# A change to a kernel

A Trainium2 kernel in raw Bass. Each change is traced through the code before it is run; then its result is given, and at the end why.

## The inputs

From the reference program:

~~~python
kernel_name = 'mk_perceiver_d1_seqx_r4_7b1e54'
~~~

The reference program's inputs, by name, type and shape:

~~~text
x: float32 [32, 32, 256]
ctx_1024: float32 [32, 257, 256]
mask_1x1xSxS2_ik1: int32 [1, 1, 32, 257]
L0_xattn_Wq: float32 [256, 256]
L0_xattn_bq: float32 [256]
L0_xattn_Wk: float32 [256, 256]
L0_xattn_bk: float32 [256]
L0_xattn_Wv: float32 [256, 256]
L0_xattn_bv: float32 [256]
L0_xattn_Wo: float32 [256, 256]
L0_xattn_bo: float32 [256]
L0_attn_W_Q: float32 [256, 256]
L0_attn_W_K: float32 [256, 256]
L0_attn_W_V: float32 [256, 256]
L0_attn_W_O: float32 [256, 256]
L0_ffn_router_w: float32 [256, 8]
L0_ffn_w0_kernel: float32 [8, 256, 1368]
L0_ffn_w1_kernel: float32 [8, 256, 1368]
L0_ffn_wo_kernel: float32 [8, 1368, 256]
~~~

## The kernel

This version passes the check below. Parts that the changes do not touch are left out, as marked.

~~~python
from contextlib import ExitStack
import concourse.bass as bass
from concourse import mybir
F32 = mybir.dt.float32
F32R = mybir.dt.float32r
I32 = mybir.dt.int32
ALU = mybir.AluOpType
ACT = mybir.ActivationFunctionType
X = mybir.AxisListType.X
P = 128
B, S, D = 32, 32, 256
SC = 257
NH, DH = 16, 16
KH = D // P
BT = P // S
TT = B // BT
HG = P // S
G = NH // HG
E, CAP = 8, 32
HF = 1368
HT = -(-HF // P)
SL = TT * CAP
WF = 3
SP_ = SL // P
EPS = 1e-5
RW, RH = 4, 3
EQ = 4
NT = EQ * HT
MASKED = -1e20
NC_ = 128 + 128 + 16 + 8 + 8 + 32 + 4 + 8 + 8 + 256
def constants():
    import numpy as np
    p = np.arange(P)
    ident = np.eye(P)
    before = (p[:, None] < p[None, :])
    freq = np.float32(10000.0) ** (np.float32(-2.0) * np.arange(DH // 2, dtype=np.float32) / np.float32(DH))
    angle = (p % S).astype(np.float32)[:, None] * freq
    cos, sin = np.cos(angle), np.sin(angle)
    causal = np.where(np.arange(S)[None, :] <= (p % S)[:, None], 0.0, -1e30)
    block = (p % 64)[:, None] // DH == np.arange(HG)
    expert = np.broadcast_to(np.arange(E) - E, (P, E))
    first_slot = np.broadcast_to(CAP * np.arange(E), (P, E))
    slot = np.broadcast_to(np.arange(E * CAP), (P, E * CAP))
    parts = [ident, before, np.repeat(cos, 2, 1), sin, -sin, causal, block, expert, first_slot, slot]
    table = np.concatenate([np.asarray(t, np.float32) for t in parts], 1)
    assert table.shape == (P, NC_)
    return table
def build(nc, x, ctx_in, mask, weights, xbq, xbk, xbv, xbo, router, w0, w1, wo, table, out):
    with ExitStack() as stack:
        program(nc, stack, x, ctx_in, mask, weights, xbq, xbk, xbv, xbo, router, w0, w1, wo, table, out)
def program(nc, stack, x, ctx_in, mask, weights, xbq, xbk, xbv, xbo, router, w0, w1, wo, table, out):
    def sb(name, shape, dt=F32, scope=stack):
        return scope.enter_context(nc.sbuf_tensor(name, shape, dt))
    def f(ap):
        return ap.bitcast(F32)
    tab = sb("tab", [P, NC_])
    at = [0]
    def column(n):
        at[0] += n
        return tab[:, at[0] - n:at[0]]
    ident, before = column(P), column(P)
    cos16, sin8, nsin8 = column(DH), column(DH // 2), column(DH // 2)
    causal, block, expert_no, first_slot, slot_no = column(S), column(HG), column(E), column(E), column(E * CAP)
    ones = sb("ones", [P, P])
    half = sb("half", [P, TT])
    WT_hi = sb("WT_hi", [P, 8, KH, D], F32R)
    WT_lo = sb("WT_lo", [P, 8, KH, D], F32R)
    x_sb = sb("x_sb", [P, TT, D])
    stat_all = sb("stat_all", [P, TT, NH, 2])
    crossed = ExitStack()
    O_all = sb("O_all", [P, TT, D], scope=crossed)
    VL_all = sb("VL_all", [P, TT, D], scope=crossed)
    crossed.close()
    y_hi, y_lo = sb("y_hi", [P, TT, D], F32R), sb("y_lo", [P, TT, D], F32R)
    bias_col = sb("bias_col", [P, 3 * KH])
    bq_col, bk_col, bv_col = (bias_col[:, KH * i:KH * i + KH] for i in range(3))
    bo_row = sb("bo_row", [P, D])
    router_sb = sb("router_sb", [P, KH, E])
    C_all = sb("C_all", [P, TT, E * CAP])
    XT_hi = sb("XT_hi", [P, KH, E, SL], F32R)
    XT_lo = sb("XT_lo", [P, KH, E, SL], F32R)
    early = ExitStack()
    mask_i = sb("mask_i", [P, SC], I32, early)
    mask_add = sb("mask_add", [P, SC], scope=early)
    QT = sb("QT", [P, KH, TT * P], scope=early)
    KLT = sb("KLT", [P, KH, B], scope=early)
    ctx_raw = sb("ctx_raw", [P, 4, KH, D], scope=early)
    prep = ExitStack()
    bias_raw = sb("bias_raw", [3 * KH, P], scope=prep)
    xn = sb("xn", [P, TT, D], scope=prep)
    bn = sb("bn", [P, TT, 6], scope=prep)
    mv = sb("mv", [P, TT, 2], scope=prep)
    rstd = sb("rstd", [P, TT], scope=prep)
    xnT_hi = sb("xnT_hi", [P, KH, TT * P], F32R, prep)
    xnT_lo = sb("xnT_lo", [P, KH, TT * P], F32R, prep)
    last_raw = sb("last_raw", [B, D], scope=prep)
    lastT_hi = sb("lastT_hi", [P, KH, B, S], F32R, prep)
    lastT_lo = sb("lastT_lo", [P, KH, B, S], F32R, prep)
    w_raw = sb("w_raw", [P, 8, KH, D], scope=prep)
    prep.close()
    ctxT_hi = sb("ctxT_hi", [P, 2, KH, 2 * P], F32R, early)
    ctxT_lo = sb("ctxT_lo", [P, 2, KH, 2 * P], F32R, early)
    KT = sb("KT", [P, 2, KH, SC + 1], scope=early)
    V = sb("V", [P, 4, 2, D], scope=early)
    Qb = sb("Qb", [P, 2, KH, HG, S], scope=early)
    Sc = sb("Sc", [P, 2, G, SC + 1], scope=early)
    Pr = sb("Pr", [P, 2, G, SC + 1], scope=early)
    nmax = sb("nmax", [P, 2, G], scope=early)
    PT = sb("PT", [P, 2, 2, G, P], scope=early)
# ... lines 110 to 144 left out
    CT = sb("CT", [P, TT, 2, P])
# ... lines 146 to 149 left out
    Y = sb("Y", [P, TT, 2, D])
    fin = sb("fin", [P, 4, D])
    bank = stack.enter_context(nc.psum_tensor("bank", [P, 8, 512], F32))
    bk = [bank[:, i, :] for i in range(8)]
    names = """const_in x_in bias_in bo_in last_in w_made w_hi w_lo router_in mask_in xbo_done
# ... lines 155 to 163 left out
        r_x_made r_x_kept diag_zero
        split_act split_dve split_pool h_made gelu_done h_done hhi_done hlo_done y_made
        y_read_act y_read_dve ct_made ct_read comb_made fin_done out_done hi2 turns_ve turns_po""".split()
    sm = {n: stack.enter_context(nc.semaphore(n)) for n in names}
    w_in = [stack.enter_context(nc.semaphore(f"w_in{i}")) for i in range(8)]
    ctx_in_sem = [stack.enter_context(nc.semaphore(f"ctx_in{i}")) for i in range(4)]
    CH = [(0, 4), (4, 8), (8, HT)]
    raw_in = [stack.enter_context(nc.semaphore(f"raw_in{i}")) for i in range(len(CH))]
    def width(t):
        return min(P, HF - t * P)
    def product3(pe, dst, a_hi, a_lo, b_hi, b_lo, first, last):
        pe.matmul(dst, a_hi, b_lo, start=first, stop=False)
        pe.matmul(dst, a_lo, b_hi, start=False, stop=False)
        return pe.matmul(dst, a_hi, b_hi, start=False, stop=last)
# ... lines 178 to 180 left out
    def free_slot(eng, n):
        if n >= 8:
            eng.wait_ge(sm["first_act"], n - 7)
            if any(by_dve[:n - 7]):
                eng.wait_ge(sm["first_dve"], sum(by_dve[:n - 7]))
    NS = len(slots)
    RAW_DMAS = [3, 3, 4]
    def split_ready(eng, e, t):
        for c, (t0, t1) in enumerate(CH):
            if t == t0:
                eng.wait_ge(raw_in[c], 16 * RAW_DMAS[c] * (e + 1))
    def exists(n, count):
        return not isinstance(n, int) or 0 <= n < count
    def beyond(n, least):
        return not isinstance(n, int) or n >= least
    def one(n):
        return slice(n, n + 1) if isinstance(n, int) else bass.ds(n, 1)
    def tile_of(array, t):
        return array[:, one(t), :].rearrange("p a n -> p (a n)")
    def halves(ap):
        return ap.rearrange("p (k n) -> p k n", k=KH)
    def front(t):
        return bk[1] if isinstance(t, int) and t == TT - 1 else bk[2]
    def back(t):
        return bk[5] if isinstance(t, int) and t == TT - 1 else bk[6]
    def values_of(t):
        return Vs[:, int(isinstance(t, int) and t == TT - 1)]
    BATCHES = [(0, TT - 2), (TT - 2, TT)]
    def late_weights(j, u):
        return {0: (3, 4), 1: (5, 6), 2: (7,)}.get(u, ()) if isinstance(j, int) and j == 0 else ()
    def pipeline(step):
        def run(eng):
            for j in range(3):
                step(j)
            with eng.Fori(3, TT - 1) as j:
                step(j)
            step(TT - 1)
        return run
    def wait_freed(eng, name, half_, n, ring):
        eng.wait_ge(sm[name], NT * half_ + max(n - ring + 1, 0) + 1)
    def done(half_, n):
        return NT * half_ + n + 2
    block_ = stack.enter_context(nc.Block())
    @block_.sync
    def _(sp):
        def load_weight(i):
            sp.dma_start(w_raw[:, i, :, :], weights[i].rearrange("(o p) n -> p o n", p=P)).then_inc(w_in[i], 16)
        sp.dma_start(tab[:, :], table).then_inc(sm["const_in"], 16)
        for i in range(WF):
            load_weight(i)
        sp.dma_start(last_raw[:, :], ctx_in[:, SC - 1, :]).then_inc(sm["last_in"], 16)
        for i, vec in enumerate((xbq, xbk, xbv)):
            sp.dma_start(bias_raw[KH * i:KH * i + KH, :], vec.rearrange("(k p) -> k p", p=P)).then_inc(sm["bias_in"], 16)
        sp.dma_start(x_sb[:, :, :], x.rearrange("(j b) s d -> (b s) j d", b=BT)).then_inc(sm["x_in"], 16)
        sp.dma_start(bo_row[:, :], xbo.rearrange("(a n) -> a n", a=1).broadcast_to([P, D])).then_inc(sm["bo_in"], 16)
        for h in range(HG):
            sp.dma_start(mask_i[h * S:(h + 1) * S, :], mask[0, 0]).then_inc(sm["mask_in"], 16)
        def load_ctx(j, first):
            for u in range(4):
                b = 4 * j + u
                if not first:
                    sp.wait_ge(sm["ctx_turned"], b - 3)
                src = ctx_in[bass.ds(b, 1), 0:2 * P, :] if not isinstance(b, int) else ctx_in[b:b + 1, 0:2 * P, :]
                sp.dma_start(ctx_raw[:, u, :, :], src.rearrange("a (t p) d -> p (a t) d", p=P)).then_inc(ctx_in_sem[u], 16)
        load_ctx(0, True)
        for i in range(WF, 8):
            load_weight(i)
        sp.dma_start(router_sb[:, :, :], router.rearrange("(k p) e -> p k e", p=P)).then_inc(sm["router_in"], 16)
        with sp.Fori(1, TT) as j:
            load_ctx(j, False)
        def load_expert(e, first):
            for c, (t0, t1) in enumerate(CH):
                if not first:
                    for s in ("split_act", "split_dve", "split_pool"):
                        sp.wait_ge(sm[s], HT * (e - 1) + t1 + 1)
                a, z = t0 * P, min(t1 * P, HF)
                for n, w in enumerate((w0, w1)):
                    src = w[bass.ds(e, 1), :, a:z] if not first else w[e:e + 1, :, a:z]
                    sp.dma_start(raw01[:, n, :, a:z], src.rearrange("a (k p) n -> p (a k) n", p=P)).then_inc(raw_in[c], 16)
                full = z // P * P
                src = wo[bass.ds(e, 1), a:full, :] if not first else wo[e:e + 1, a:full, :]
                sp.dma_start(raw2[:, t0:full // P, :], src.rearrange("a (t p) n -> p (a t) n", p=P)).then_inc(raw_in[c], 16)
                if full < z:
                    src = wo[bass.ds(e, 1), full:z, :] if not first else wo[e:e + 1, full:z, :]
                    sp.dma_start(raw2[0:z - full, HT - 1, :], src.rearrange("a p n -> p (a n)")).then_inc(raw_in[c], 16)
        sp.wait_ge(sm["o_read"], B)
        sp.wait_ge(sm["stats_moved"], B)
        load_expert(0, True)
        with sp.Fori(1, E) as e:
            load_expert(e, False)
        out_v = out.rearrange("(j b) s d -> (b s) j d", b=BT)
        for j in range(TT):
            sp.wait_ge(sm["fin_done"], j + 1)
            sp.dma_start(out_v[:, j, :], fin[:, j % 4, :]).then_inc(sm["out_done"], 16)
        sp.wait_ge(sm["out_done"], 16 * TT)
    @block_.tensor
    def _(pe):
        pe.wait_ge(sm["const_in"], 16)
        for n, (kind, i) in enumerate(slots):
            dst = bk[n % 8]
            free_slot(pe, n)
            if kind == "bias":
                pe.wait_ge(sm["bias_in"], 48)
                last = pe.transpose(dst[:, 0:3 * KH], bias_raw[:, :], ident[0:3 * KH, 0:3 * KH])
            elif kind == "w":
                pe.wait_ge(w_in[i], 16)
                for k in range(KH):
                    for o in range(KH):
                        last = pe.transpose(dst[:, k * D + o * P:k * D + (o + 1) * P],
                                            w_raw[:, i, o, k * P:(k + 1) * P], ident)
            elif kind == "xT":
                pe.wait_ge(sm["ln1_done"], 2 * i + 2)
                for k in range(KH):
                    for j in range(2):
                        last = pe.transpose(dst[:, k * D + j * P:k * D + (j + 1) * P],
                                            xn[:, 2 * i + j, k * P:(k + 1) * P], ident)
            elif kind == "q":
                t, n0 = i // 2, i % 2 * 512
                if i == 0:
                    pe.wait_ge(sm["first_act"], n)
                    pe.wait_ge(sm["first_dve"], sum(by_dve[:n]))
                for k in range(KH):
                    last = product3(pe, dst, WT_hi[:, 0, k, t * P:(t + 1) * P], WT_lo[:, 0, k, t * P:(t + 1) * P],
                                    xnT_hi[:, k, n0:n0 + 512], xnT_lo[:, k, n0:n0 + 512], k == 0, k == KH - 1)
            elif kind == "lastT":
                pe.wait_ge(sm["last_in"], 16)
                for k in range(KH):
                    last = pe.transpose(dst[:, k * B:(k + 1) * B], last_raw[:, k * P:(k + 1) * P], ident[0:B, 0:B])
            elif kind == "kl":
                pe.wait_ge(sm["first_act"], n)
                pe.wait_ge(sm["first_dve"], sum(by_dve[:n]))
                for t in range(KH):
                    for k in range(KH):
                        last = product3(pe, dst[:, t * B:(t + 1) * B], WT_hi[:, 1, k, t * P:(t + 1) * P],
                                        WT_lo[:, 1, k, t * P:(t + 1) * P], lastT_hi[:, k, :, 0], lastT_lo[:, k, :, 0],
# ... lines 316 to 409 left out
        def turn_weight(i):
            pe.wait_ge(w_in[i], 16)
            if i >= WF + 2:
                pe.wait_ge(sm["w_lo"], i - WF - 1)
            for k in range(KH):
                for o in range(KH):
                    last = pe.transpose(bk[(2, 6)[(i - WF) % 2]][:, k * D + o * P:k * D + (o + 1) * P],
                                        w_raw[:, i, o, k * P:(k + 1) * P], ident)
            last.then_inc(sm["w_made"], 1)
# ... lines 419 to 438 left out
        def turn_norm(t):
            if not exists(t, TT):
                return
            pe.wait_ge(sm["b_y"], t + 1)
            for k in range(KH):
                last = pe.transpose(front(t)[:, k * P:(k + 1) * P], y1[:, k * P:(k + 1) * P], ident)
            last.then_inc(sm["b_yT_made"], 1)
# ... lines 446 to 467 left out
        def scores(t, gp, gh):
            if not exists(t, TT):
                return
            if (gp, gh) == (0, 0):
                pe.wait_ge(sm["b_kT"], t + 1)
                pe.wait_ge(sm["b_qT"], t + 1)
            elif (gp, gh) == (1, 0):
                pe.wait_ge(sm["b_s0_made"], t + 1)
            for b in range(BT):
                at_ = ((gp * 2 + gh) * BT + b) * S
                last = pe.matmul(front(t)[:, at_:at_ + S], qTb[64 * gp:64 * gp + 64, gh, b, :, :],
                                 kT[64 * gp:64 * gp + 64, gh, b * S:(b + 1) * S], start=True, stop=True)
            if gh == 1:
                last.then_inc(sm[("b_s0_made", "b_s_made")[gp]], 1)
        def turn_self_probs(t):
            if not exists(t, TT):
                return
            pe.wait_ge(sm["b_exp"], t + 1)
            for g in range(G):
                last = pe.transpose(back(t)[:, g * P:(g + 1) * P], pr2[:, g % 2, g // 2, :, :], ident)
            last.then_inc(sm["b_pT_made"], 1)
        def self_outputs(t, g):
            if not exists(t, TT):
                return
            if g == 0:
                pe.wait_ge(sm["b_pT_act"], t + 1)
                pe.wait_ge(sm["b_pT_dve"], t + 1)
            for h in range(HG):
                c = (g * HG + h) * (DH + 1)
                last = pe.matmul(back(t)[:, c:c + DH + 1], PTd[:, g, h, :, :], values_of(t)[:, g * HG + h, :], start=True, stop=True)
            if g == G - 1:
                last.then_inc(sm["b_o_made"], 1)
        def turn_self(t):
            if not exists(t, TT):
                return
            pe.wait_ge(sm["b_o"], t + 1)
            for k in range(KH):
                last = pe.transpose(back(t)[:, k * P:(k + 1) * P], O2[:, k * P:(k + 1) * P], ident)
            last.then_inc(sm["b_oT_made"], 1)
# ... lines 507 to 515 left out
        def turn_router(t):
            if not exists(t, TT):
                return
            pe.wait_ge(sm["c_y"], t + 1)
            for k in range(KH):
                last = pe.transpose(back(t)[:, k * P:(k + 1) * P], y2[:, k * P:(k + 1) * P], ident)
            last.then_inc(sm["c_yT_made"], 1)
        def logits(t):
            if not exists(t, TT):
                return
            pe.wait_ge(sm["c_yT"], t + 1)
            for k in range(KH):
                last = pe.matmul(back(t)[:, 0:E], yTf[:, k, :], router_sb[:, k, :], start=k == 0, stop=k == KH - 1)
            last.then_inc(sm["c_logits_made"], 1)
# ... lines 530 to 539 left out
                    project_out(j - 3)
                elif u == 2:
                    turn_cross(j - 1)
                elif u == 3:
                    turn_norm(j - 1)
                turn_ctx(b + 2, (u + 2) % 4, 16 * (j + 1 + (u + 2) // 4))
                outputs(b - 2, (u - 2) % 4)
                if u == 0:
                    turn_qk(j - 2)
                elif u == 1:
                    scores(j - 2, 0, 1)
                elif u == 2:
                    turn_self_probs(j - 2)
                energies(b, u, 1)
                if u == 1:
                    logits(j - 3)
                elif u == 2:
                    project_cross(j - 1)
                elif u == 3:
                    project_self(j - 1, False)
                    turn_self(j - 2)
                keys(b + 1, (u + 1) % 4)
                if u == 0:
                    turn_router(j - 3)
                elif u == 1:
                    scores(j - 2, 1, 0)
                elif u == 2:
                    self_outputs(j - 2, 0)
                turn_probs(b - 1, (u - 1) % 4, 0)
                if u == 2:
                    self_outputs(j - 2, 1)
                turn_probs(b - 1, (u - 1) % 4, 1)
                if u == 1:
                    scores(j - 2, 1, 1)
                elif u == 2:
                    self_outputs(j - 2, 2)
                values(b + 1, (u + 1) % 4)
                if u == 0:
                    scores(j - 2, 0, 0)
                elif u == 2:
                    self_outputs(j - 2, 3)
                for i in late_weights(j, u):
                    turn_weight(i)
        pipeline(step)(pe)
        def positions(k):
            t0, t1 = BATCHES[k]
            n = (t1 - t0) * E
            pe.wait_ge(sm["r_chosen"], k + 1)
            pe.matmul(bk[0][:, 0:2 * n], before, chosen[:, :, t0:t1, :], start=True, stop=True)
            pe.matmul(bk[0][:, 2 * n:3 * n], ones[:, :], chosen[:, 0, t0:t1, :], start=True, stop=True)\
              .then_inc(sm["r_pos_made"], 1)
        def dispatch(t):
            pe.wait_ge(sm["c_kept"], t + 1)
            pe.wait_ge(sm["r_disp"], t + 1)
            if t >= 1:
                pe.wait_ge(sm["r_x_kept"], t)
            for i, src in enumerate((y_hi, y_lo)):
                for m in range(KH):
                    last = pe.matmul(bk[3 + i][:, m * D:(m + 1) * D], src[:, t, m * P:(m + 1) * P], disp[:, t % 2, :],
                                     start=True, stop=True)
            last.then_inc(sm["r_x_made"], 1)
        def turn_weights_of(i):
            if i >= 1:
                pe.wait_ge(sm["ct_read"], i)
            for q in range(4):
                t, k = 2 * i + q // 2, q % 2
                last = pe.transpose(bk[7][:, q * P:(q + 1) * P], C_all[:, t, k * P:(k + 1) * P], ident)
            last.then_inc(sm["ct_made"], 1)
        y_, z = TT - 2, TT - 1
        turn_probs(B - 1, (B - 1) % 4, 0)
        project_self(y_, True)
        project_out(y_ - 1)
        turn_probs(B - 1, (B - 1) % 4, 1)
        outputs(B - 2, (B - 2) % 4)
        turn_qk(y_)
        outputs(B - 1, (B - 1) % 4)
        turn_router(y_ - 1)
        scores(y_, 0, 0)
        scores(y_, 0, 1)
        turn_cross(z)
        scores(y_, 1, 0)
        project_cross(z)
        scores(y_, 1, 1)
        logits(y_ - 1)
        turn_norm(z)
        project_self(z, False)
        turn_self_probs(y_)
        project_self(z, True)
        turn_qk(z)
        self_outputs(y_, 0)
        self_outputs(y_, 1)
        scores(z, 0, 0)
        scores(z, 0, 1)
        scores(z, 1, 0)
        positions(0)
        scores(z, 1, 1)
        self_outputs(y_, 2)
        self_outputs(y_, 3)
        turn_self(y_)
        dispatch(0)
        turn_self_probs(z)
        project_out(y_)
        dispatch(1)
        for g in range(G):
            self_outputs(z, g)
        turn_router(y_)
        turn_self(z)
        logits(y_)
        dispatch(2)
        project_out(z)
        dispatch(3)
        turn_router(z)
        logits(z)
        dispatch(4)
        turn_weights_of(0)
        turn_weights_of(1)
        dispatch(5)
        turn_weights_of(2)
        positions(1)
        dispatch(y_)
        dispatch(z)
        turn_weights_of(3)
        pe.wait_ge(sm["r_x_kept"], TT)
        pe.wait_ge(sm["ct_read"], 4)
        def up(half_, n):
            if n >= NT:
                return
            e, t = EQ * half_ + n // HT, n % HT
            w = width(t)
            pe.wait_ge(sm["split_act"], done(half_, n))
            pe.wait_ge(sm["split_dve"], done(half_, n))
            wait_freed(pe, "h_done", half_, n, RH)
            for i in range(2):
                for k in range(KH):
                    last = product3(pe, bk[3 * i + n % RH][0:w, 0:SL], W01_hi[:, n % RW, i, k, 0:w],
                                    W01_lo[:, n % RW, i, k, 0:w], XT_hi[:, k, one(e), :], XT_lo[:, k, one(e), :],
                                    k == 0, k == KH - 1)
            last.then_inc(sm["h_made"], 1)
        def down(half_, n):
            q, t = n // HT, n % HT
            w = width(t)
            pe.wait_ge(sm["hhi_done"], done(half_, n))
            pe.wait_ge(sm["hlo_done"], done(half_, n))
            pe.wait_ge(sm["split_pool"], done(half_, n))
            if t == 0:
                for by in ("y_read_act", "y_read_dve"):
                    pe.wait_ge(sm[by], EQ * half_ + max(q - 1, 0) + 1)
            for h in range(SP_):
                last = product3(pe, bk[6 + q % 2][:, h * D:(h + 1) * D], hid_hi[0:w, n % RW, h * P:(h + 1) * P],
                                hid_lo[0:w, n % RW, h * P:(h + 1) * P], W2_hi[0:w, n % RW, :], W2_lo[0:w, n % RW, :],
                                t == 0 and h == 0, t == HT - 1 and h == SP_ - 1)
            last.then_inc(sm["y_made"], 1)
        pe.sem_inc(sm["h_made"], 1)
        pe.sem_inc(sm["y_made"], 1)
        with pe.Fori(0, E // EQ) as half_:
            up(half_, 0)
            up(half_, 1)
            for n in range(NT):
                up(half_, n + 2)
                down(half_, n)
        pe.wait_ge(sm["y_read_dve"], E + 1)
        pe.wait_ge(sm["y_read_act"], E + 1)
        for t in range(TT):
            for k in range(2):
                last = pe.matmul(bk[t][:, 0:D], CT[:, t, k, :], Y[:, t, k, :], start=k == 0, stop=k == 1)
            last.then_inc(sm["comb_made"], 1)
    @block_.scalar
    def _(ac):
        for n, (kind, i) in enumerate(slots):
            src = bk[n % 8]
            ac.wait_ge(sm["first_made"], n + 1)
            if kind == "bias":
                last = ac.activation(bias_col[:, :], src[:, 0:3 * KH], ACT.Copy)
            elif kind == "w":
                last = ac.activation(WT_hi[:, i, :, :], src.rearrange("p (k n) -> p k n", k=KH), ACT.Copy)
            elif kind == "xT":
                last = ac.activation(xnT_hi[:, :, i * D:(i + 1) * D], src.rearrange("p (k n) -> p k n", k=KH), ACT.Copy)
            elif kind == "q":
                t, n0 = i // 2, i % 2 * 512
                last = ac.activation(QT[:, t, n0:n0 + 512], src, ACT.Identity, bias=bq_col[:, t:t + 1])
            elif kind == "lastT":
                last = ac.activation(lastT_hi[:, :, :, :].rearrange("p k b s -> p (k b) s"),
                                     src[:, 0:KH * B].unsqueeze(2).broadcast_to([P, KH * B, S]), ACT.Copy)
            elif kind == "kl":
                for t in range(KH):
                    last = ac.activation(KLT[:, t, :], src[:, t * B:(t + 1) * B], ACT.Identity, bias=bk_col[:, t:t + 1])
            elif kind == "vl":
                last = ac.activation(VL_all[:, 2 * i:2 * i + 2, :], src.rearrange("p (k n) -> p k n", k=2), ACT.Copy)
            last.then_inc(sm["first_act"], 1)
        def split_weight(i):
            ac.wait_ge(sm["w_made"], i - WF + 1)
            ac.activation(WT_hi[:, i, :, :], halves(bk[(2, 6)[(i - WF) % 2]]), ACT.Copy).then_inc(sm["w_hi"], 1)
        def split_ctx(b, r):
            if not exists(b, B):
                return
            ac.wait_ge(sm["ctx_turned"], b + 1)
            if beyond(b, 2):
                ac.wait_ge(sm["v_made"], b - 1)
            ac.activation(ctxT_hi[:, r % 2, :, :], halves(bk[0]), ACT.Copy).then_inc(sm["ctx_hi"], 1)
# ... lines 739 to 788 left out
        def keep_self_values(t):
            keep(t, "b_v_made", values_of(t)[:, :, 0:DH], front(t)[:, 0:D].rearrange("p (h d) -> p h d", d=DH), "b_v")
        def split_norm(t):
            keep(t, "b_yT_made", yT_hi[:, :, :], halves(front(t)[:, 0:D]), "b_yT_hi")
        def keep_self_keys(t):
            keep(t, "b_qkT_made", kT[:, :, :], halves(front(t)[:, D:2 * D]), "b_kT")
        def split_self(t):
            keep(t, "b_oT_made", O2T_hi[:, :, :], halves(back(t)[:, 0:D]), "b_oT_hi")
        def keep_router(t):
            keep(t, "c_yT_made", yTf[:, :, :], halves(back(t)[:, 0:D]), "c_yT")
        def keep_logits(t):
            if exists(t, TT):
                keep(t, "c_logits_made", tile_of(lg, t), back(t)[:, 0:E], "c_lg")
# ... lines 802 to 852 left out
        pipeline(step)(ac)
        def split(half_, n):
            if n >= NT:
                return
            e, t = EQ * half_ + n // HT, n % HT
            w = width(t)
            split_ready(ac, e, t)
            wait_freed(ac, "h_made", half_, n, RW)
            ac.activation(W01_hi[:, n % RW, :, :, 0:w].rearrange("p i k n -> p (i k) n"),
                          raw01[:, :, :, t * P:t * P + w].rearrange("p i k n -> p (i k) n"), ACT.Copy)\
              .then_inc(sm["split_act"], 1)
        def keep_expert(half_, q):
            ac.wait_ge(sm["y_made"], done(half_, HT * q + HT - 1))
            for g in range(2):
                dst = Y[q * CAP:(q + 1) * CAP, g::4, one(half_), :].rearrange("p h a n -> p (h a) n")
                last = ac.activation(dst, halves(bk[6 + q % 2][g * CAP:(g + 1) * CAP, :]), ACT.Copy)
            last.then_inc(sm["y_read_act"], 1)
        ac.sem_inc(sm["split_act"], 1)
        ac.sem_inc(sm["gelu_done"], 1)
        ac.sem_inc(sm["hhi_done"], 1)
        ac.sem_inc(sm["y_read_act"], 1)
        def router_exp(k):
            t0, t1 = BATCHES[k]
            ac.wait_ge(sm["r_shifted"], k + 1)
            ac.activation(eq_[:, t0:t1, :], rest[:, t0:t1, :], ACT.Exp).then_inc(sm["r_exp"], 1)
        def keep_inputs(t):
            ac.wait_ge(sm["r_x_made"], t + 1)
            for i, dst in enumerate((XT_hi, XT_lo)):
                last = ac.activation(dst[:, :, :, t * CAP:(t + 1) * CAP],
                                     bk[3 + i].rearrange("p (k e c) -> p k e c", k=KH, e=E), ACT.Copy)
            last.then_inc(sm["r_x_kept"], 1)
        def keep_weights_of(i):
            ac.wait_ge(sm["ct_made"], i + 1)
            ac.activation(CT[:, 2 * i:2 * i + 2, :, :], bk[7].rearrange("p (t k n) -> p t k n", t=2, k=2), ACT.Copy)\
              .then_inc(sm["ct_read"], 1)
        y_, z = TT - 2, TT - 1
        keep_probs(B - 1, (B - 1) % 4)
        keep_self_values(y_)
        keep_self_keys(y_)
        keep_router(y_ - 1)
        split_cross(z)
        keep_logits(y_ - 1)
        split_norm(z)
        self_exp(y_)
        router_exp(0)
        spread_probs(y_)
        keep_self_values(z)
        keep_self_keys(z)
        self_exp(z)
        split_self(y_)
        keep_inputs(0)
        spread_probs(z)
        keep_inputs(1)
        keep_router(y_)
        split_self(z)
        keep_logits(y_)
        keep_inputs(2)
        keep_inputs(3)
        keep_router(z)
        keep_logits(z)
        keep_inputs(4)
        keep_weights_of(0)
        keep_weights_of(1)
        router_exp(1)
        keep_inputs(5)
        keep_weights_of(2)
        keep_inputs(y_)
        keep_inputs(z)
        keep_weights_of(3)
        with ac.Fori(0, E // EQ) as half_:
            for n in range(3):
                split(half_, n)
            for n in range(NT):
                w = width(n % HT)
                ac.wait_ge(sm["h_made"], done(half_, n))
                wait_freed(ac, "h_done", half_, n, RH)
                ac.activation(act[0:w, n % RH, :], bk[n % RH][0:w, 0:SL], ACT.Gelu_apprx_tanh).then_inc(sm["gelu_done"], 1)
                split(half_, n + 3)
                ac.wait_ge(sm["h_done"], done(half_, n))
                wait_freed(ac, "y_made", half_, n, RW)
                ac.activation(hid_hi[0:w, n % RW, :], hid[0:w, n % RH, :], ACT.Copy).then_inc(sm["hhi_done"], 1)
                if n % HT == 2 and n > HT:
                    keep_expert(half_, n // HT - 1)
            keep_expert(half_, EQ - 1)
    @block_.vector
    def _(ve):
        ve.memset(ones[:, :], 1.0)
        ve.memset(half[:, :], -0.5).then_inc(sm["ones_set"], 1)
        def low(n, kind, i):
            ve.wait_ge(sm["first_act"], n + 1)
            src = bk[n % 8]
            if kind == "w":
                hi, lo = WT_hi[:, i, :, :], WT_lo[:, i, :, :]
            elif kind == "xT":
                hi, lo = xnT_hi[:, :, i * D:(i + 1) * D], xnT_lo[:, :, i * D:(i + 1) * D]
            if kind == "lastT":
                hi, lo = (z[:, :, :, :].rearrange("p k b s -> p (k b) s") for z in (lastT_hi, lastT_lo))
                src = src[:, 0:KH * B].unsqueeze(2).broadcast_to([P, KH * B, S])
            else:
                src = halves(src)
            ve.tensor_tensor(lo, src, f(hi), ALU.subtract).then_inc(sm["first_dve"], 1)
        for n, (kind, i) in enumerate(slots):
            if kind in ("w", "lastT"):
                low(n, kind, i)
        ve.wait_ge(sm["x_in"], 16)
        for j in range(TT):
            ve.bn_stats(bn[:, j, :], x_sb[:, j, :]).then_inc(sm["ln1_stats"], 1)
        ve.wait_ge(sm["ln1_stats"], TT)
        for j in range(TT):
            ve.bn_aggr(mv[:, j, :], bn[:, j, :]).then_inc(sm["ln1_stats"], 1)
        ve.wait_ge(sm["ln1_stats"], 2 * TT)
        ve.tensor_scalar(mv[:, :, 1], mv[:, :, 1], EPS, None, ALU.add).then_inc(sm["ln1_var"], 1)
        ve.wait_ge(sm["ln1_rstd"], 1)
        for j in range(TT):
            ve.tensor_scalar(xn[:, j, :], x_sb[:, j, :], mv[:, j, 0:1], rstd[:, j:j + 1], ALU.subtract, ALU.mult)\
              .then_inc(sm["ln1_done"], 1)
        for n, (kind, i) in enumerate(slots):
            if kind == "xT":
                low(n, kind, i)
        ve.wait_ge(sm["mask_in"], 64)
        ve.tensor_scalar(mask_add[:, :], mask_i[:, :], 0.0, MASKED * 4.0, ALU.is_equal, ALU.mult).then_inc(sm["maskb_set"], 1)
        def split_weight(i):
            ve.wait_ge(sm["w_hi"], i - WF + 1)
            ve.tensor_tensor(WT_lo[:, i, :, :], halves(bk[(2, 6)[(i - WF) % 2]]), f(WT_hi[:, i, :, :]), ALU.subtract)\
              .then_inc(sm["w_lo"], 1)
        def split_ctx(b, r):
            if not exists(b, B):
                return
            ve.wait_ge(sm["ctx_hi"], b + 1)
            if beyond(b, 2):
                ve.wait_ge(sm["v_made"], b - 1)
            ve.tensor_tensor(ctxT_lo[:, r % 2, :, :], halves(bk[0]), f(ctxT_hi[:, r % 2, :, :]), ALU.subtract)\
              .then_inc(sm["ctx_lo"], 1)
        def maxima(b, r, pair):
# ... lines 987 to 989 left out
            for q in range(2):
                g = 2 * pair + q
                if beyond(b, 2):
                    ve.wait_ge(sm["p_ready"], 4 * b - 7 + g)
                ve.sem_inc(sm["turns_ve"], 1)
                ve.tensor_tensor_reduce(Sc[:, r % 2, g, 0:SC], bk[3 + q][:, 0:SC], mask_add[:, :], -0.25, 3e38,
                                        ALU.add, ALU.min, nmax[:, r % 2, g:g + 1]).then_inc(sm["s_read"], 1)
        def rows_of(array, b, r):
            t = b // BT if isinstance(b, int) else (b - r) // BT
            return array[r * S:(r + 1) * S, one(t)]
# ... lines 1000 to 1008 left out
        def move_stats(b, r):
            ve.wait_ge(sm["p_ready"], 4 * b + 4)
            rows = rows_of(stat_all, b, r).rearrange("p a h k -> p (a h) k").rearrange("p (g h) k -> p g h k", h=HG)
            for h in range(HG):
                last = ve.tensor_copy(rows[:, :, h, :], Pr[h * S:(h + 1) * S, r % 2, :, SC - 1:SC + 1])
            last.then_inc(sm["stats_moved"], 1)
# ... lines 1015 to 1024 left out
        def invert_sums(t):
# ... lines 1026 to 1028 left out
            if beyond(t, 1):
                ve.wait_ge(sm["a_norm"], t)
            ve.sem_inc(sm["turns_ve"], 1)
            ve.reciprocal(rinv[:, :], stat_all[:, one(t), :, 1].rearrange("p a h -> p (a h)")).then_inc(sm["a_inv"], 1)
        def split_cross(t):
# ... lines 1034 to 1040 left out
        def add_and_norm(t, who, part):
# ... lines 1042 to 1055 left out
            if beyond(t, 1):
                ve.wait_ge(sm[who + "_y"], t)
            ve.sem_inc(sm["turns_ve"], 1)
            ve.bn_stats(ln_bn[who][:, :], tile_of(x_sb, t)).then_inc(sm[who + "_bn"], 1)
            ve.wait_ge(sm[who + "_bn"], t + 1)
            ve.sem_inc(sm["turns_ve"], 1)
            ve.bn_aggr(ln_mv[who][:, :], ln_bn[who][:, :]).then_inc(sm[who + "_mv"], 1)
            ve.wait_ge(sm[who + "_mv"], t + 1)
            ve.tensor_scalar(ln_mv[who][:, 1:2], ln_mv[who][:, 1:2], EPS, None, ALU.add).then_inc(sm[who + "_var"], 1)
        def low_parts(t, hi_done, lo, src, hi, ready):
            if not exists(t, TT):
                return
            ve.wait_ge(sm[hi_done], t + 1)
            ve.tensor_tensor(lo, src, f(hi), ALU.subtract).then_inc(sm[ready], 1)
        def split_norm(t):
            low_parts(t, "b_yT_hi", yT_lo[:, :, :], halves(front(t)[:, 0:D]), yT_hi[:, :, :], "b_yT_lo")
        def split_self(t):
            low_parts(t, "b_oT_hi", O2T_lo[:, :, :], halves(back(t)[:, 0:D]), O2T_hi[:, :, :], "b_oT_lo")
# ... lines 1074 to 1086 left out
        def spread_queries(t):
            if not exists(t, TT):
                return
            ve.wait_ge(sm["b_kT"], t + 1)
            if beyond(t, 1):
                ve.wait_ge(sm["b_s_made"], t)
            ve.tensor_tensor(qTb[:, :, :, :, :].rearrange("p k b h s -> p (k b) h s"),
                             front(t)[:, 0:D].rearrange("p (kb s) -> p kb s", s=S).unsqueeze(2).broadcast_to([P, KH * BT, HG, S]),
                             block.unsqueeze(1).unsqueeze(3).broadcast_to([P, KH * BT, HG, S]), ALU.mult)\
              .then_inc(sm["b_qT"], 1)
        flat = lambda t: t[:, :, :, :, :].rearrange("p a g b s -> p (a g b) s")
        def shift_scores(t):
            if not exists(t, TT):
                return
            ve.wait_ge(sm["b_s_made"], t + 1)
            if beyond(t, 1):
                ve.wait_ge(sm["b_exp"], t)
            ve.scalar_tensor_tensor(out=flat(sc2), in0=front(t).rearrange("p (q s) -> p q s", s=S), scalar=0.25,
                                    in1=causal.unsqueeze(1).broadcast_to([P, NH, S]), op0=ALU.mult, op1=ALU.add)\
              .then_inc(sm["b_scaled"], 1)
            ve.wait_ge(sm["b_scaled"], t + 1)
            ve.tensor_reduce(mx2[:, :], flat(sc2), X, ALU.max).then_inc(sm["b_max"], 1)
            ve.wait_ge(sm["b_max"], t + 1)
            ve.tensor_tensor(flat(sc2), flat(sc2), mx2[:, :].unsqueeze(2).broadcast_to([P, NH, S]), ALU.subtract)\
              .then_inc(sm["b_shift"], 1)
        def normalise(t):
            if not exists(t, TT):
                return
            ve.wait_ge(sm["b_o_made"], t + 1)
            sums = back(t)[:, 0:NH * (DH + 1)].rearrange("p (h d) -> p h d", d=DH + 1)
            ve.reciprocal(inv2[:, :], sums[:, :, DH]).then_inc(sm["b_inv"], 1)
            ve.wait_ge(sm["b_inv"], t + 1)
            ve.tensor_tensor(O2[:, :].rearrange("p (h d) -> p h d", d=DH), sums[:, :, 0:DH],
                             inv2[:, :].unsqueeze(2).broadcast_to([P, NH, DH]), ALU.mult).then_inc(sm["b_o"], 1)
# ... lines 1121 to 1134 left out
        def step(j):
            for u in range(4):
# ... lines 1137 to 1161 left out
                if u == 1:
                    shift_scores(j - 2)
                elif u == 2:
                    add_and_norm(j - 1, "b", 1)
# ... lines 1166 to 1170 left out
        def chain(ins):
            ins.then_inc(sm["r_dve"], 1)
            count[0] += 1
            ve.wait_ge(sm["r_dve"], count[0])
        def batch(k):
            t = slice(*BATCHES[k])
            n = t.stop - t.start
            return t, n, (lambda a: a[:, t].unsqueeze(2).broadcast_to([P, n, E])), \
                (lambda a: a.unsqueeze(1).broadcast_to([P, n, E]))
        def shift_logits(k):
            t, n, per_expert, _ = batch(k)
            ve.wait_ge(sm["c_lg"], t.stop)
            chain(ve.tensor_reduce(rmax[:, t], lg[:, t, :], X, ALU.max))
            ve.tensor_tensor(rest[:, t, :], lg[:, t, :], per_expert(rmax), ALU.subtract).then_inc(sm["r_shifted"], 1)
        def gates_of(k):
            t, n, per_expert, _ = batch(k)
            ve.wait_ge(sm["r_exp"], k + 1)
            chain(ve.tensor_reduce(rsum[:, t], eq_[:, t, :], X, ALU.add))
            chain(ve.reciprocal(rinv_[:, t], rsum[:, t]))
            chain(ve.tensor_tensor(gates[:, t, :], eq_[:, t, :], per_expert(rinv_), ALU.mult))
        def choose(k, c):
            t, n, per_expert, per_tile = batch(k)
            src = (gates, rest)[c]
            chain(ve.tensor_reduce(gate[:, c, t], src[:, t, :], X, ALU.max))
            chain(ve.tensor_tensor(eq_[:, t, :], src[:, t, :], per_expert(gate[:, c, :]), ALU.is_equal))
            chain(ve.tensor_tensor(pick[:, t, :], eq_[:, t, :], per_tile(expert_no), ALU.mult))
            chain(ve.tensor_reduce(lowest[:, t], pick[:, t, :], X, ALU.min))
            chain(ve.tensor_tensor(chosen[:, c, t, :], per_tile(expert_no), per_expert(lowest), ALU.is_equal))
            if c == 0:
                chain(ve.tensor_tensor(weighted[:, t, :], chosen[:, 0, t, :], gates[:, t, :], ALU.mult))
                chain(ve.tensor_tensor(rest[:, t, :], gates[:, t, :], weighted[:, t, :], ALU.subtract))
            else:
                ve.sem_inc(sm["r_chosen"], 1)
        def slots_of(k):
            t, n, _, _ = batch(k)
            ve.wait_ge(sm["r_pos_made"], k + 1)
            bank_pos = bk[0][:, 0:3 * n * E].rearrange("p (w t e) -> p w t e", w=3, t=n)
            chain(ve.tensor_scalar(counted[:, t, :], bank_pos[:, 2], float(CAP), None, ALU.min))
            ve.tensor_copy(pos[:, 0, t, :], bank_pos[:, 0])
            chain(ve.tensor_tensor(pos[:, 1, t, :], bank_pos[:, 1], counted[:, t, :], ALU.add))
            chain(ve.tensor_scalar(over[:, :, t, :], pos[:, :, t, :], float(CAP), 1e4, ALU.is_ge, ALU.mult))
            chain(ve.tensor_tensor(over[:, :, t, :], over[:, :, t, :], pos[:, :, t, :], ALU.add))
            chain(ve.tensor_tensor(over[:, :, t, :], over[:, :, t, :],
                                   first_slot.unsqueeze(1).unsqueeze(1).broadcast_to([P, 2, n, E]), ALU.add))
            chain(ve.tensor_tensor(over[:, :, t, :], over[:, :, t, :], chosen[:, :, t, :], ALU.mult))
            chain(ve.tensor_reduce(slot_of[:, :, t], over[:, :, t, :], X, ALU.add))
        def weigh(t):
            ve.tensor_scalar(C_all[:, t, :], slot_no, slot_of[:, 0, t:t + 1], gate[:, 0, t:t + 1], ALU.is_equal, ALU.mult)
            if t >= 2:
                ve.wait_ge(sm["r_both"], t - 1)
            ve.tensor_scalar(second[:, t % 2, :], slot_no, slot_of[:, 1, t:t + 1], gate[:, 1, t:t + 1],
                             ALU.is_equal, ALU.mult).then_inc(sm["r_first"], 1)
        def tokens_of(t):
            ve.wait_ge(sm["r_both"], t + 1)
            if t >= 2:
                ve.wait_ge(sm["r_x_made"], t - 1)
            ve.tensor_scalar(disp[:, t % 2, :], C_all[:, t, :], 0.0, None, ALU.not_equal).then_inc(sm["r_disp"], 1)
        y_, z = TT - 2, TT - 1
        keep_probs(B - 1, (B - 1) % 4, 0)
        add_and_norm(y_ - 1, "c", 0)
        keep_probs(B - 1, (B - 1) % 4, 1)
        keep_outputs(B - 2, (B - 2) % 4)
        add_and_norm(y_ - 1, "c", 1)
        invert_sums(z)
        spread_queries(y_)
        keep_outputs(B - 1, (B - 1) % 4)
        split_cross(z)
        add_and_norm(z, "b", 0)
        add_and_norm(z, "b", 1)
        split_norm(z)
        shift_scores(y_)
        rotate(z)
        shift_logits(0)
        spread_probs(y_)
        gates_of(0)
        choose(0, 0)
        spread_queries(z)
        choose(0, 1)
        slots_of(0)
        weigh(0)
        weigh(1)
        shift_scores(z)
        tokens_of(0)
        normalise(y_)
        split_self(y_)
        tokens_of(1)
        spread_probs(z)
        weigh(2)
        add_and_norm(y_, "c", 0)
        add_and_norm(y_, "c", 1)
        tokens_of(2)
        weigh(3)
        tokens_of(3)
        weigh(4)
        normalise(z)
        split_self(z)
        add_and_norm(z, "c", 0)
        tokens_of(4)
        add_and_norm(z, "c", 1)
        weigh(5)
        tokens_of(5)
        shift_logits(1)
        gates_of(1)
        choose(1, 0)
        choose(1, 1)
        slots_of(1)
        weigh(y_)
        weigh(z)
        tokens_of(y_)
        tokens_of(z)
        def split(half_, n):
            if n >= NT:
                return
            e, t = EQ * half_ + n // HT, n % HT
            w = width(t)
            split_ready(ve, e, t)
            ve.wait_ge(sm["split_act"], done(half_, n))
            wait_freed(ve, "h_made", half_, n, RW)
            ve.tensor_tensor(W01_lo[:, n % RW, :, :, 0:w].rearrange("p i k n -> p (i k) n"),
                             raw01[:, :, :, t * P:t * P + w].rearrange("p i k n -> p (i k) n"),
                             f(W01_hi[:, n % RW, :, :, 0:w]).rearrange("p i k n -> p (i k) n"), ALU.subtract)\
              .then_inc(sm["split_dve"], 1)
        def keep_expert(half_, q):
            ve.wait_ge(sm["y_made"], done(half_, HT * q + HT - 1))
            for g in range(2, 4):
                dst = Y[q * CAP:(q + 1) * CAP, g::4, one(half_), :].rearrange("p h a n -> p (h a) n")
                last = ve.tensor_copy(dst, halves(bk[6 + q % 2][g * CAP:(g + 1) * CAP, :]))
            last.then_inc(sm["y_read_dve"], 1)
        ve.sem_inc(sm["split_dve"], 1)
        ve.sem_inc(sm["h_done"], 1)
        ve.sem_inc(sm["hlo_done"], 1)
        ve.sem_inc(sm["y_read_dve"], 1)
        with ve.Fori(0, E // EQ) as half_:
            for n in range(3):
                split(half_, n)
            for n in range(NT):
                w = width(n % HT)
                ve.wait_ge(sm["gelu_done"], done(half_, n))
                wait_freed(ve, "hhi_done", half_, n, RH)
                wait_freed(ve, "hlo_done", half_, n, RH)
                ve.tensor_tensor(hid[0:w, n % RH, :], bk[3 + n % RH][0:w, 0:SL], act[0:w, n % RH, :], ALU.mult)\
                  .then_inc(sm["h_done"], 1)
                split(half_, n + 3)
                ve.wait_ge(sm["hhi_done"], done(half_, n))
                wait_freed(ve, "y_made", half_, n, RW)
                ve.tensor_tensor(hid_lo[0:w, n % RW, :], hid[0:w, n % RH, :], f(hid_hi[0:w, n % RW, :]), ALU.subtract)\
                  .then_inc(sm["hlo_done"], 1)
                if n % HT == 2 and n > HT:
                    keep_expert(half_, n // HT - 1)
            keep_expert(half_, EQ - 1)
        for j in range(TT):
            ve.wait_ge(sm["comb_made"], j + 1)
            if j >= 4:
                ve.wait_ge(sm["out_done"], 16 * 4)
            ve.tensor_tensor(fin[:, j % 4, :], bk[j][:, 0:D], x_sb[:, j, :], ALU.add).then_inc(sm["fin_done"], 1)
    @block_.gpsimd
    def _(po):
        po.wait_ge(sm["ones_set"], 1)
        po.wait_ge(sm["ln1_var"], 1)
        po.tensor_tensor(rstd[:, :], mv[:, :, 1], half[:, :], ALU.pow).then_inc(sm["ln1_rstd"], 1)
        po.wait_ge(sm["const_in"], 16)
        po.wait_ge(sm["bo_in"], 16)
        po.wait_ge(sm["ln1_done"], TT)
        for j in range(TT):
            po.tensor_tensor(x_sb[:, j, :], x_sb[:, j, :], bo_row[:, :], ALU.add).then_inc(sm["xbo_done"], 1)
        po.wait_ge(sm["first_act"], NS)
        po.wait_ge(sm["first_dve"], sum(by_dve))
        def spread(b, r):
            if not exists(b, B):
                return
            if beyond(b, 2):
                po.wait_ge(sm["s_made"], 2 * b - 2)
            for_b = slice(b * S, (b + 1) * S) if isinstance(b, int) else bass.ds(b * S, S)
            po.tensor_tensor(Qb[:, r % 2, :, :, :], QT[:, :, for_b].unsqueeze(2).broadcast_to([P, KH, HG, S]),
                             block.unsqueeze(1).unsqueeze(3).broadcast_to([P, KH, HG, S]), ALU.mult)\
              .then_inc(sm["qb_ready"], 1)
            po.tensor_copy(KT[:, r % 2, :, 2 * P:SC], KLT[:, :, one(b)]).then_inc(sm["kl_ready"], 1)
        def by_head(ap):
            return ap.rearrange("p (h d) -> p h d", d=DH)
        def finish_cross(t):
            if not exists(t, TT):
                return
            if beyond(t, 1):
                po.wait_ge(sm["a_oT_made"], t)
            po.wait_ge(sm["a_inv"], t + 1)
            prob = stat_all[:, one(t), :, 0].rearrange("p a h -> p (a h)")
            po.tensor_tensor(by_head(Ot[:, :]), by_head(tile_of(VL_all, t)), prob.unsqueeze(2).broadcast_to([P, NH, DH]),
                             ALU.mult).then_inc(sm["a_last"], 1)
            po.wait_ge(sm["o_read"], BT * t + BT)
            po.wait_ge(sm["a_last"], t + 1)
            po.tensor_tensor(Ot[:, :], Ot[:, :], tile_of(O_all, t), ALU.add).then_inc(sm["a_add"], 1)
            po.wait_ge(sm["a_add"], t + 1)
            po.tensor_tensor(by_head(Ot[:, :]), by_head(Ot[:, :]), rinv[:, :].unsqueeze(2).broadcast_to([P, NH, DH]),
                             ALU.mult).then_inc(sm["a_norm"], 1)
        def rotate(t):
            if not exists(t, TT):
                return
            po.wait_ge(sm["b_cos"], t + 1)
            po.wait_ge(sm["b_sin"], t + 1)
            po.tensor_tensor(qk[:, :], qk[:, :], qk_s[:, :, :].rearrange("p h d -> p (h d)"), ALU.add).then_inc(sm["b_rope"], 1)
        def power(t, who):
            if not exists(t, TT):
                return
            po.wait_ge(sm[who + "_var"], t + 1)
            po.tensor_tensor(ln_r[who][:, :], ln_mv[who][:, 1:2], half[:, 0:1], ALU.pow).then_inc(sm[who + "_r"], 1)
        def keep_normed(t):
            if not exists(t, TT):
                return
            po.wait_ge(sm["c_y"], t + 1)
            po.sem_inc(sm["turns_po"], 1)
            po.tensor_copy(tile_of(y_hi, t), y2[:, :]).then_inc(sm["c_rounded"], 1)
            po.wait_ge(sm["c_rounded"], t + 1)
# ... lines 1383 to 1402 left out
        def add_choices(t):
            po.wait_ge(sm["r_first"], t + 1)
            po.tensor_tensor(C_all[:, t, :], C_all[:, t, :], second[:, t % 2, :], ALU.add).then_inc(sm["r_both"], 1)
# ... lines 1406 to 1423 left out
        po.wait_ge(sm["r_x_kept"], TT)
        po.sem_inc(sm["split_pool"], 1)
        with po.Fori(0, E // EQ) as half_:
            for n in range(NT):
                e, t = EQ * half_ + n // HT, n % HT
                w = width(t)
                split_ready(po, e, t)
                wait_freed(po, "y_made", half_, n, RW)
                po.sem_inc(sm["turns_po"], 1)
                po.tensor_copy(W2_hi[0:w, n % RW, :], raw2[0:w, t, :]).then_inc(sm["hi2"], 1)
                po.wait_ge(sm["hi2"], NT * half_ + n + 1)
                po.tensor_tensor(W2_lo[0:w, n % RW, :], raw2[0:w, t, :], f(W2_hi[0:w, n % RW, :]), ALU.subtract)\
                  .then_inc(sm["split_pool"], 1)
_SQUARE = ["L0_xattn_Wq", "L0_xattn_Wk", "L0_xattn_Wv", "L0_xattn_Wo", "L0_attn_W_Q", "L0_attn_W_K", "L0_attn_W_V",
           "L0_attn_W_O"]
_INS = ["x", "ctx_1024", "mask_1x1xSxS2_ik1", *_SQUARE, "L0_xattn_bq", "L0_xattn_bk", "L0_xattn_bv", "L0_xattn_bo",
        "L0_ffn_router_w", "L0_ffn_w0_kernel", "L0_ffn_w1_kernel", "L0_ffn_wo_kernel"]
def make(nc, arrays):
    ap = {n: nc.dram_tensor(f"in_{n}", a.shape, mybir.dt.from_np(a.dtype), kind="ExternalInput").ap()
          for n, a in arrays.items()}
    out = nc.dram_tensor("out", (B, S, D), F32, kind="ExternalOutput").ap()
    build(nc, ap["x"], ap["ctx_1024"], ap["mask_1x1xSxS2_ik1"], [ap[n] for n in _SQUARE], ap["L0_xattn_bq"],
          ap["L0_xattn_bk"], ap["L0_xattn_bv"], ap["L0_xattn_bo"], ap["L0_ffn_router_w"], ap["L0_ffn_w0_kernel"],
          ap["L0_ffn_w1_kernel"], ap["L0_ffn_wo_kernel"], ap["table"], out)
# ... lines 1448 to 1458 left out
~~~

## The check

Each version is built for the chip and then run in the instruction-level simulator with its race detector on. The run must end, and the outputs must be finite and agree with the reference within bounds. A version can fail by a data race, a semaphore race, a deadlock, NaN or inf, wrong values, a read of memory that it has not written, or a refusal by the build. The simulator fills memory that was never written with NaN and refuses most reads of bytes that still belong to an earlier tile. The race detector takes semaphore waits and drains, with what follows from them, as order. Queue order serves between TensorE's matmuls and transposes, except in the row-tile case below; on another engine it does not order a compute instruction's write after an earlier compute instruction's read, whatever the distance. It also counts as data races, when nothing orders them, two engines on one PSUM bank and 32-partition quadrant, reads included; two matmuls from different row tiles of one tiling mode into one bank and quadrant; and two Pool instructions in which different Q7 cores both read or both write the same 16 partitions, the cores being counted from each operand's start partition. A wait on an engine's compute instruction covers its earlier compute instructions. Most reads of SBUF or PSUM bytes last written under another tensor's name are refused, padding included.

## Change 1, to the kernel above

~~~diff
--- before.py
+++ after.py
@@ -268,6 +268,8 @@
         load_expert(0, True)
         with sp.Fori(1, E) as e:
             load_expert(e, False)
+        sp.wait_ge(raw_in[0], 16 * RAW_DMAS[0] * E)
+        sp.sem_inc(raw_in[0], 16 * RAW_DMAS[0])
         out_v = out.rearrange("(j b) s d -> (b s) j d", b=BT)
         for j in range(TT):
             sp.wait_ge(sm["fin_done"], j + 1)
@@ -581,6 +583,7 @@
                 for i in late_weights(j, u):
                     turn_weight(i)
         pipeline(step)(pe)
+        pe.sem_inc(sm["h_made"], 1)
         def positions(k):
             t0, t1 = BATCHES[k]
             n = (t1 - t0) * E
@@ -629,9 +632,9 @@
         self_outputs(y_, 0)
         self_outputs(y_, 1)
         scores(z, 0, 0)
+        positions(0)
         scores(z, 0, 1)
         scores(z, 1, 0)
-        positions(0)
         scores(z, 1, 1)
         self_outputs(y_, 2)
         self_outputs(y_, 3)
@@ -689,7 +692,6 @@
                                 hid_lo[0:w, n % RW, h * P:(h + 1) * P], W2_hi[0:w, n % RW, :], W2_lo[0:w, n % RW, :],
                                 t == 0 and h == 0, t == HT - 1 and h == SP_ - 1)
             last.then_inc(sm["y_made"], 1)
-        pe.sem_inc(sm["h_made"], 1)
         pe.sem_inc(sm["y_made"], 1)
         with pe.Fori(0, E // EQ) as half_:
             up(half_, 0)
@@ -914,14 +916,14 @@
         keep_weights_of(0)
         keep_weights_of(1)
         router_exp(1)
+        for n in range(3):
+            split(0, n)
         keep_inputs(5)
         keep_weights_of(2)
         keep_inputs(y_)
         keep_inputs(z)
         keep_weights_of(3)
         with ac.Fori(0, E // EQ) as half_:
-            for n in range(3):
-                split(half_, n)
             for n in range(NT):
                 w = width(n % HT)
                 ac.wait_ge(sm["h_made"], done(half_, n))
@@ -933,7 +935,10 @@
                 ac.activation(hid_hi[0:w, n % RW, :], hid[0:w, n % RH, :], ACT.Copy).then_inc(sm["hhi_done"], 1)
                 if n % HT == 2 and n > HT:
                     keep_expert(half_, n // HT - 1)
+            split(half_ + 1, 0)
             keep_expert(half_, EQ - 1)
+            split(half_ + 1, 1)
+            split(half_ + 1, 2)
     @block_.vector
     def _(ve):
         ve.memset(ones[:, :], 1.0)
@@ -1247,9 +1252,9 @@
         spread_queries(z)
         choose(0, 1)
         slots_of(0)
+        shift_scores(z)
         weigh(0)
         weigh(1)
-        shift_scores(z)
         tokens_of(0)
         normalise(y_)
         split_self(y_)
@@ -1300,9 +1305,9 @@
         ve.sem_inc(sm["h_done"], 1)
         ve.sem_inc(sm["hlo_done"], 1)
         ve.sem_inc(sm["y_read_dve"], 1)
+        for n in range(3):
+            split(0, n)
         with ve.Fori(0, E // EQ) as half_:
-            for n in range(3):
-                split(half_, n)
             for n in range(NT):
                 w = width(n % HT)
                 ve.wait_ge(sm["gelu_done"], done(half_, n))
@@ -1317,7 +1322,10 @@
                   .then_inc(sm["hlo_done"], 1)
                 if n % HT == 2 and n > HT:
                     keep_expert(half_, n // HT - 1)
+            split(half_ + 1, 0)
             keep_expert(half_, EQ - 1)
+            split(half_ + 1, 1)
+            split(half_ + 1, 2)
         for j in range(TT):
             ve.wait_ge(sm["comb_made"], j + 1)
             if j >= 4:
~~~

### Trace

1. The diff, in order.
 - sync: after the expert loop, a wait for `raw_in[0]` >= 16·3·8 = 384, then `sem_inc` of 48.
 - tensor: the single increment of `h_made` moves to just after `pipeline(step)`; `positions(0)` (bank 0) moves between `scores(z, 0, 0)` and `scores(z, 0, 1)` (bank 1).
 - scalar: `split(0, 0..2)` is hoisted before `keep_inputs(5)`; the splits at the head of each trip go; `split(half_ + 1, 0)` comes before the last `keep_expert`, and 1 and 2 after it. Touched: `W01_hi`, `raw01`, `split_act`.
 - vector: `shift_scores(z)` moves ahead of `weigh(0)`; `split(0, 0..2)` moves before the loop; the same tail splits. Touched: `W01_lo`, `split_dve`.

2. Constants: HT = ceil(1368/128) = 11 and NT = 44, a multiple of RW = 4 but not of RH = 3. `split` uses only `n % RW`, so tiles 0, 1, 2 of a half take slots 0, 1, 2, and the preceding half ends on slot 3.

3. Could the hoisted scalar splits stall? `split_ready(ac, 0, 0)` needs `raw_in[0]` >= 48. Its three chunk-0 DMAs are issued once `o_read` and `stats_moved` reach 32, neither of which needs router work. `wait_freed(ac, "h_made", 0, n, RW)` needs 1 for n = 0..2, given by the moved `pe.sem_inc`. The scalar `sem_inc(split_act, 1)` stands earlier on its queue. The tensor queue reaches its increment before the tail, so nothing circular arises. Left at its old place, after `ct_read` >= 4, that increment would have blocked scalar before `keep_weights_of(2)` and (3); the move closes that.

4. Does the early `h_made` increment weaken a later wait? The value is 1 before any `up`, as before. `done(0, 0)` = 2 needs the first `up`. All increments of it come from TensorE. The first `up` still stands after `r_x_kept` >= 8 and `ct_read` >= 4. No wait gains a second source.

5. Whose bytes does the first `W01_hi` write replace? The allocation lines are left out. What is ordered before it: scalar has passed `keep_weights_of(1)`, so `ct_made` >= 2, whose matmul follows every attention product and `dispatch(4)` on TensorE; a wait on an engine's compute instruction covers its earlier compute instructions. It has also passed `router_exp(1)`, so `r_shifted` >= 2, which follows vector's attention work and `tokens_of(5)`. Attention buffers are therefore finished. Router buffers such as `disp` are still in use; whether any shares bytes with `W01_hi` is in unseen lines and cannot be charged.
 Vector's `W01_lo` write additionally comes after `tokens_of(z)`.

6. Trip half_ = 0, at the tail. `split(1, 0)`: e = 4, t = 0, needs `raw_in[0]` >= 16·3·5 = 240, and `h_made` >= 44 + 0 + 1 = 45. The latter is the initial 1 plus all 44 `up` calls; `up(0, 43)` is issued in PE's trip n = 41, so it never needs the tail. Chunk 0 of expert 4 needs the three split counts at 11·3 + 4 + 1 = 38, i.e. tiles 0..36 split; Pool gets there through `y_made` >= 34, with no use of a tail split. Vector needs `split_act` >= 46 = 1 + 44 + 1, exactly scalar's new one.

7. Is a slot overwritten while read? Tail slot 0 was last used by n = 40, slot 1 by 41, slot 2 by 42. `h_made` >= 45 covers all those matmuls. Vector's old reads of `W01_hi` are covered too: each `up` waited for `split_dve`. `raw01` chunk 0 for expert 5 is loaded only at counts 44 + 4 + 1 = 49, after tile 3 of expert 4 is split on all three engines. This closes.

8. Does the half boundary deadlock over Y? PE half 1: `up(1, 0)` needs `split_act` and `split_dve` at 46, both before the last `keep_expert`. `up(1, 1)` needs 47, given after `keep_expert(0, 3)`, which waits `y_made` >= 45, meaning all 44 downs; these precede on PE. `down(1, 0)` then needs `y_read_*` >= 5, reached by that keep. The chain advances.

9. Trip half_ = 1: `split(2, 0)` gives e = 8 and needs `raw_in[0]` >= 16·3·9 = 432. Eight experts give 384, which alone would hang. Sync adds 48 after it has waited for 384: 432 exactly. That wait depends only on expert 7's loads. Could the 48 stand in for a DMA count? No; all DMA increments have landed before it, so the waits at 384 and below are met by DMAs alone, and 432 only after both. `h_made` >= 89 is met by 1 + 88. These splits reread expert 7's bytes of `raw01` (a slice within it, columns 0..383), and write slots that no later matmul reads. Extra counts on `split_act` and `split_dve` end at 92, after sync's last threshold 11·6 + 11 + 1 = 78. Harmless. Tile index t stays 0..2, no expert-8 address is formed.

10. `positions(0)` earlier: it waits `r_chosen` >= 1 from `choose(0, 1)`. Before that vector needs `r_exp` (from `c_lg` >= 6, `logits(y_ - 1)` earlier on PE), `spread_probs(y_)` and `spread_queries(z)`: `b_kT` 8 after `turn_qk(z)`, `b_s_made` >= 7 after `scores(y_, 1, 1)`. All sit earlier on PE. No circle. Bank 0 was last used by the cross-attention, long evacuated, while scores sit in bank 1. `scores(z, 0, 1)` still precedes (1, 0), which waits `b_s0_made`, so the two row tiles in bank 1 stay apart.

11. `shift_scores(z)` before `weigh(0)`: it waits `b_s_made` >= 8 from `scores(z, 1, 1)`. Between `positions(0)` and that, PE waits on nothing from `weigh`. `b_exp` >= 7 comes from `self_exp(y_)`, whose input was already shifted. Bank 1's reader is ordered by `b_s_made`; `slots_of(0)` reads bank 0, a different bank. Its chained last write to `slot_of` still lies before `weigh(0)`. The next PE steps, `self_outputs(y_, 2)` on, use bank 6.

12. Operands: no new form; `half_ + 1` enters only semaphore thresholds. A 48 increment on a DMA semaphore is a multiple of 16, matching the Trainium skill's DMA page, which asks for waits at multiples of 16; the one issued here comes with no DMA in flight on it.

13. Weighing: the counts agree at both halves and the extra final round is fed by sync. The riskiest new access is the early `W01_hi` write; `ct_made` >= 2 and `r_shifted` >= 2 close it for attention buffers, and the residual doubt is the unseen layout against router buffers. The forecast is that the version passes.

Verdict before the run: it passes the check (chance of passing: 82 in 100).

### Result

The version passed the check.

## Why change 1 passed

A near version deadlocked:

~~~text
DeadlockException: Deadlock detected!
simulate(): machine quiescent with 5 timeline(s) still parked — deadlock:
  The program has branches, so an instruction said to be still to come may never run.
  Core 0: DVE is stuck at I-7875 (FusedRegOps, just before kernel.py:1294): raw_in0 (Sem236) is 384 and must be >= 432. Everything found on this core that adds to it has run; SP I-153 (DMACopy, kernel.py:263) is the last in program order.
  Core 0: ACT is stuck at I-7814 (FusedRegOps, just before kernel.py:862): raw_in0 (Sem236) is 384 and must be >= 432. Everything found on this core that adds to it has run; SP I-153 (DMACopy, kernel.py:263) is the last in program order.
[cut]
~~~

From that version to this one:

~~~diff
--- before.py
+++ after.py
@@ -63,5 +63,4 @@
     causal, block, expert_no, first_slot, slot_no = column(S), column(HG), column(E), column(E), column(E * CAP)
     ones = sb("ones", [P, P])
-    gelu_first = sb("gelu_first", [P, 1])
     half = sb("half", [P, TT])
     WT_hi = sb("WT_hi", [P, 8, KH, D], F32R)
@@ -270,4 +269,6 @@
         with sp.Fori(1, E) as e:
             load_expert(e, False)
+        sp.wait_ge(raw_in[0], 16 * RAW_DMAS[0] * E)
+        sp.sem_inc(raw_in[0], 16 * RAW_DMAS[0])
         out_v = out.rearrange("(j b) s d -> (b s) j d", b=BT)
         for j in range(TT):
@@ -916,5 +917,4 @@
         keep_weights_of(1)
         router_exp(1)
-        ac.activation(gelu_first[:, :], half[:, 0:1], ACT.Gelu_apprx_tanh)
         for n in range(3):
             split(0, n)
@@ -936,8 +936,8 @@
                 if n % HT == 2 and n > HT:
                     keep_expert(half_, n // HT - 1)
-            with ac.Fori(half_, E // EQ - 1):
-                for n in range(3):
-                    split(half_ + 1, n)
+            split(half_ + 1, 0)
             keep_expert(half_, EQ - 1)
+            split(half_ + 1, 1)
+            split(half_ + 1, 2)
     @block_.vector
     def _(ve):
@@ -1323,8 +1323,8 @@
                 if n % HT == 2 and n > HT:
                     keep_expert(half_, n // HT - 1)
-            with ve.Fori(half_, E // EQ - 1):
-                for n in range(3):
-                    split(half_ + 1, n)
+            split(half_ + 1, 0)
             keep_expert(half_, EQ - 1)
+            split(half_ + 1, 1)
+            split(half_ + 1, 2)
         for j in range(TT):
             ve.wait_ge(sm["comb_made"], j + 1)
~~~

The easiest break is the last trip, `half_` = 1. `split(half_ + 1, 0)` then forms e = 8 and `split_ready` asks for 16·3·9 = 432, while eight real experts bring `raw_in[0]` only to 384.

The line that saves it is `sp.sem_inc(raw_in[0], 16 * RAW_DMAS[0])`, which adds 48. It stands behind `sp.wait_ge(raw_in[0], 16 * RAW_DMAS[0] * E)`, so it cannot stand in for an unfinished DMA. Waits up to 384 are met by DMAs alone, and 432 only after both.

The near version had no such increment. It put the next half's splits in `ac.Fori(half_, E // EQ - 1)` and the same on vector, apparently expecting no trip at `half_` = 1. The message shows DVE and ACT both parked with `raw_in0` at 384 and needing 432, so the e = 8 wait was reached even with bounds (1, 1). Why the empty range did not skip it is not printed; a body that runs at least once is likely. This version runs the round unconditionally and feeds it.

The round does no harm. `h_made` reaches 89 = 1 + 88, `split_act` reaches 90 before vector's first tail split passes, and the writes go to `W01` slots that no later matmul reads. That arithmetic comes from the code; the deadlock comes from the message.

On a chip. No chip run of this version is shown, and a pass in the simulator leaves that open.

The trace in hindsight. The forecast was right. Step 9 decided it: 432 needed, 384 from DMAs, 48 added after they land, final split counts of 92; all recount correctly. Steps 6 to 8 correctly close the half boundary (45, 46, 47, and 5 for `y_read_act` and `y_read_dve`).

Step 11 is false in "The next PE steps, self_outputs(y_, 2) on, use bank 6": that holds through `turn_self(y_)`; then `dispatch(0)` writes banks 3 and 4, and `turn_self_probs(z)` writes bank 5. The conclusion stands.

Step 5 left open whether `W01_hi` shares bytes with live router buffers, since the allocations are left out. The pass settles that for the checker.

To carry over. When splits for the next half are moved to the tail of a loop, work out their semaphore thresholds on the last trip and find what supplies each one, even where an empty dynamic range seems meant to skip them. If an extra increment supplies it, check that it waits for every real DMA first.
